# A change to a kernel

A Trainium2 kernel in raw Bass. Each change is traced through the code before it is run; then its result is given, and at the end why.

## The inputs

The reference program's inputs, by name, type and shape:

~~~text
x: float32 [128, 32, 128]
ctx_1024: float32 [128, 257, 128]
mask_BxSxS2_ik1: int32 [128, 32, 257]
L0_xattn_Wq: float32 [128, 128]
L0_xattn_bq: float32 [128]
L0_xattn_Wk: float32 [128, 128]
L0_xattn_bk: float32 [128]
L0_xattn_Wv: float32 [128, 128]
L0_xattn_bv: float32 [128]
L0_xattn_Wo: float32 [128, 128]
L0_xattn_bo: float32 [128]
L0_attn_w_q: float32 [128, 128]
L0_attn_w_k: float32 [128, 32]
L0_attn_w_v: float32 [128, 32]
L0_attn_w_o: float32 [128, 128]
L0_ffn_Wg: float32 [128, 8]
L0_ffn_W1: float32 [8, 128, 256]
L0_ffn_W2: float32 [8, 256, 128]
~~~

## The kernel

This version passes the check below. Parts that the changes do not touch are left out, as marked.

~~~python
from contextlib import ExitStack
import numpy as np
import concourse.bass as bass
from concourse import mybir
F32 = mybir.dt.float32
I32 = mybir.dt.int32
ALU = mybir.AluOpType
ACT = mybir.ActivationFunctionType
AX_X = mybir.AxisListType.X
P = 128
HD = 8
NG = 4
SQ = 32
BT = P // SQ
BIG = float(2.0 ** 100)
EPS = 1e-5
def shape_constants(B, S):
    c = np.arange(P)
    one = np.float32
    out = {}
    out["ident"] = np.eye(P, dtype=one)
    out["headmask"] = (((c % 32) // HD)[:, None] == np.arange(4)[None, :]).astype(one)
    out["ownhead"] = ((c // HD)[:, None] == np.arange(16)[None, :]).astype(one)
    out["groupmask"] = (np.arange(4)[:, None] == (c // 32)[None, :]).astype(one)
    out["quadmask"] = ((c // 32)[:, None] == np.arange(4)[None, :]).astype(one)
    f = (c % HD) % 4
    inv = (1.0 / np.float32(10000.0) ** (np.arange(4, dtype=one) * 2.0 / HD)).astype(one)
    ang = (np.arange(S, dtype=one)[None, :] * inv[f][:, None]).astype(one)
# ... lines 29 to 31 left out
    same = e[:, None] == e[None, :]
    out["same_expert"] = same.astype(one)
    out["earlier_tile"] = (same & (t[:, None] < t[None, :])).astype(one)
    out["rank"] = np.broadcast_to(8.0 - np.arange(8), (P, 8)).astype(one).copy()
    return out
_CONSTS = ["ident", "headmask", "ownhead", "groupmask", "quadmask", "rope", "same_expert", "earlier_tile", "rank"]
def perceiver_block(nc, x, ctx_in, mask, Wq, bq, Wk, bk, Wv, bv, Wo, bo,
                    w_q, w_k, w_v, w_o, Wg, W1, W2,
                    c_ident, c_head, c_own, c_group, c_quad, c_rope, c_same, c_earlier, c_rank, out):
    NB, S, D = x.shape
    S2 = ctx_in.shape[1]
    T = NB * S
    NT = T // P
    KC = (S2 - 1) // P
    E, F = Wg.shape[1], W1.shape[2]
    FC = F // P
    CAP = max(1, T // E)
    assert (D, S, NB % BT, S2 - KC * P, E) == (P, SQ, 0, 1, 8)
    SCALE = 1.0 / float(np.sqrt(np.float32(HD)))
    HALVES = NT // 16
    with ExitStack() as ctx:
        def sb(name, shape, dt=F32):
            return ctx.enter_context(nc.sbuf_tensor(name, shape, dt))
        def sem(name):
            return ctx.enter_context(nc.semaphore(name))
        psum = [ctx.enter_context(nc.psum_tensor(f"bank{i}", [P, 512], F32)) for i in range(8)]
        ident = sb("ident", [P, P])
        headmask = sb("headmask", [P, 4])
        ownhead = sb("ownhead", [P, 16])
        groupmask = sb("groupmask", [4, P])
        quadmask = sb("quadmask", [P, 4])
        rope = sb("rope", [P, 2, S])
        same = sb("same", [P, P])
        earlier = sb("earlier", [P, P])
        rank = sb("rank", [P, 8])
        wq_s = sb("wq_s", [P, P])
        wk_s = sb("wk_s", [P, P])
        wv_s = sb("wv_s", [P, P])
        wo_s = sb("wo_s", [P, P])
# ... lines 71 to 73 left out
        BROW = sb("BROW", [P, P])
# ... lines 75 to 84 left out
        X = sb("X", [P, NT, P])
        QT = sb("QT", [P, T])
        OT = sb("OT", [P, T])
        XTT = QT
# ... lines 89 to 93 left out
        RSUM = sb("RSUM", [P, NT, BT, NG])
        RIN = sb("RIN", [P, 4, NT, NG])
        xn = sb("xn", [P, 2, 4, P])
        xg = sb("xg", [P, 2, 512])
        CX = sb("CX", [P, BT, KC, P])
        CXE = sb("CXE", [1, BT, P])
        MK = sb("MK", [P, BT, S2], I32)
        MB = sb("MB", [P, BT, S2])
        CT = sb("CT", [P, 2, S2])
        KT = sb("KT", [P, 2, S2])
        VT = sb("VT", [P, BT, KC * P])
        VR = sb("VR", [4, BT, P])
        VE = sb("VE", [4, BT, P])
        QB = sb("QB", [P, BT, NG * 4, SQ])
        SM = sb("SM", [P, NG, S2])
        MN = sb("MN", [P, NG])
        PR = sb("PR", [P, 2, NG, S2])
        PT = sb("PT", [P, NG, KC * P])
        PTE = sb("PTE", [4, 2, P])
        OC = sb("OC", [P, 2, 2 * P])
        xt = sb("xt", [P, 4, P])
        TQ = sb("TQ", [P, 4, 4, P])
        QKR = sb("QKR", [P, 4, 2, P])
        QD = sb("QD", [P, 4, BT, 4, SQ])
        KB = sb("KB", [P, 4, BT, NG, SQ])
        VB = sb("VB", [P, 4, BT, NG, HD])
        SX = sb("SX", [P, 4, 16, SQ])
# ... lines 121 to 123 left out
        SP = sb("SP", [P, 4, BT, P])
        SO = sb("SO", [P, 4, P])
        RIE = xt
        OTN = SO
        PRB = sb("PRB", [P, NT, E])
        rmx = sb("rmx", [P, NT])
        PRT = sb("PRT", [P, HALVES, P])
# ... lines 131 to 138 left out
        SEL = sb("SEL", [P, NT, E])
        KEY = sb("KEY", [P, NT, E])
        RT = sb("RT", [P, NT, E])
        any_ = sb("any_", [P, NT])
        GATE = sb("GATE", [P, NT, E])
        HT = sb("HT", [P, 2, FC, 512])
        LATE = 2
        KEPT = [[OT[:, e * 512:(e + 1) * 512] for e in range(E)],
# ... lines 147 to 150 left out
        NLX = 4
# ... lines 152 to 164 left out
        brow_all = sem("brow_all")
        brow_sp = sem("brow_sp")
# ... lines 167 to 172 left out
        pe_s = sem("pe_s")
        pe_t = sem("pe_t")
        pe_a = sem("pe_a")
        ev_l = sem("ev_l")
        ev_k = sem("ev_k")
        ev_v = sem("ev_v")
        ev_t = sem("ev_t")
        ev_o = sem("ev_o")
# ... lines 181 to 186 left out
        dve_min = sem("dve_min")
        act_exp = sem("act_exp")
        pool_q = sem("pool_q")
# ... lines 190 to 254 left out
        def wait_reuse(eng, s, v):
            if not (isinstance(v, int) and v <= 0):
                eng.wait_ge(s, v)
        def pipeline(eng, stages, n, width, lags):
            def step(t, j):
                for lag, body in stages:
                    if not isinstance(t, int) or 0 <= t - lag < n:
                        body(t - lag, (j - lag) % width)
# ... lines 263 to 269 left out
            for t in range(max(fill, n - width), n + lags):
                step(t, t % width)
        def mm(o, l, r, start=True, stop=True):
            return nc.tensor.matmul(o, l, r, start=start, stop=stop, skip_group_check=True)
        def tr(o, i, n=P):
            return nc.tensor.transpose(o, i, ident[0:n, 0:n])
        small = [(wq_s, Wq), (wk_s, Wk), (wv_s, Wv), (wo_s, Wo), (ident, c_ident), (headmask, c_head), (ownhead, c_own),
                 (groupmask, c_group), (quadmask, c_quad), (same, c_same), (earlier, c_earlier),
                 (rank, c_rank), (sw_q, w_q), (sw_k, w_k), (sw_v, w_v), (wg_s, Wg)]
        NW = 16 * (len(small) + 6 + 3 + 1)
        @block.sync
        def _(sp):
            for j in range(NLX):
                n = NT // NLX
                sp.dma_start(X[:, j * n:(j + 1) * n, :], x_tiles[:, j * n:(j + 1) * n, :]).then_inc(ld_x[j], 16)
            def load_batch(i, b, first):
                if not first:
                    sp.wait_ge(pe_l, i * BT + (b - BT + 1))
                sp.dma_start(CX[:, b, :, :], ctx_in[bass.ds(i * BT + b, 1), 0:KC * P, :]
                             .rearrange("a (j p) c -> p (a j) c", p=P)).then_inc(ld_ctx[b], 16)
                sp.dma_start(CXE[0:1, b, :], ctx_in[bass.ds(i * BT + b, 1), KC * P, :]).then_inc(ld_ctx[b], 16)
                if not first:
                    sp.wait_ge(pool_m, i * BT + (b - BT + 1))
                for r in range(4):
                    sp.dma_start(MK[r * SQ:(r + 1) * SQ, b, :],
                                 mask[bass.ds(i * BT + b, 1), :, :].rearrange("a q k -> (a q) k"))\
                        .then_inc(ld_mask[b], 16)
# ... lines 297 to 303 left out
            def store(g):
                sp.dma_start(out_tiles[:, bass.ds(g * 4, 4), :], X[:, bass.ds(g * 4, 4), :]).then_inc(st_out, 16)
            for g in range(LATE):
                sp.wait_ge(f_late, (g + 1) * (4 * E))
# ... lines 308 to 313 left out
        def _(act):
# ... lines 315 to 327 left out
            def evac_x(u, h):
                act.wait_ge(n0_tr, u + 1)
                wait_reuse(act, n0_q, u - 1)
                nc.scalar.activation(xg[:, h, :], psum[h][:, :], ACT.Copy).then_inc(n0_xt, 1)
            def evac_q(u, h):
                act.wait_ge(n0_q, u + 1)
                nc.scalar.activation(QT[:, bass.ds(u * 512, 512)], psum[2 + h][:, :], ACT.Identity,
                                     bias=qbias[:, :], scale=-SCALE).then_inc(n0_qt, 1)
            act.wait_ge(n0_bias, 1)
            pipeline(act, [(0, evac_x), (1, evac_q)], NT // 4, 2, 2)
            def evac_ctx(n, b):
                act.wait_ge(pe_l, n + 1)
                nc.scalar.activation(CT[:, b % 2, :], psum[0][:, 0:S2], ACT.Copy).then_inc(ev_l, 1)
            def evac_k(n, b):
                act.wait_ge(pe_k, n + 1)
                nc.scalar.activation(KT[:, b % 2, :], psum[1][:, 0:S2], ACT.Identity,
                                     bias=bias[:, 1:2]).then_inc(ev_k, 1)
            def exp_group(n, i, b, g):
                act.wait_ge(dve_min, 4 * n + (g + 1))
                nc.scalar.activation(PR[:, b % 2, g, :], SM[:, g, :], ACT.Exp, bias=MN[:, g:g + 1], scale=-1.0,
                                     accum_out=RSUM[:, bass.ds(i, 1), b, g:g + 1].rearrange("p a g -> p (a g)"))\
                    .then_inc(act_exp, 1)
            def evac_last_key(m, b):
                act.wait_ge(pe_e, m + 1)
                nc.scalar.activation(PTE[:, b % 2, :], psum[1][0:4, 3 * P:4 * P], ACT.Copy).then_inc(ev_e, 1)
            def evac_values(n, b):
                act.wait_ge(pe_v, n + 1)
                nc.scalar.activation(VT[:, b, :], psum[0][:, 0:KC * P], ACT.Copy)
                nc.scalar.activation(VR[:, b, :], psum[0][0:4, KC * P:KC * P + P], ACT.Copy).then_inc(ev_w, 1)
            def evac_out(q, bank, first):
                act.wait_ge(pe_o, 2 * q + 2)
                if not first:
                    act.wait_ge(pool_o, q - 1)
                nc.scalar.activation(OC[:, bank % 2, :], psum[bank][:, 0:2 * P], ACT.Copy).then_inc(ev_o, 1)
            def batch(i, b, more, first_tile, second_tile=False):
                n = i * BT + b
                nb = (b + 1) % BT
                exp_group(n, i, b, 0)
                if more:
                    evac_ctx(n + 1, nb)
                exp_group(n, i, b, 1)
                if more:
                    evac_k(n + 1, nb)
                if b % 2 == 1 and (b == 3 or not first_tile):
                    evac_out(i * 2 + (b - 3) // 2, 6 + (b == 1), first_tile or (second_tile and b == 1))
                exp_group(n, i, b, 2)
                exp_group(n, i, b, 3)
                if not first_tile or b >= 1:
                    evac_last_key(n - 1, (b - 1) % BT)
                if more:
                    evac_values(n + 1, nb)
            nc.scalar.activation(warm[:, :], warm[:, :], ACT.Exp)
            evac_ctx(0, 0)
            evac_k(0, 0)
# ... lines 382 to 389 left out
            for b in range(BT):
                batch(NT - 1, b, b < BT - 1, False)
            evac_last_key(NB - 1, BT - 1)
            evac_out(NB // 2 - 1, 7, False)
            act.wait_ge(n1_std, 1)
            nc.scalar.activation(std[:, :], std[:, :], ACT.Sqrt).then_inc(n1_rstd, 1)
            nc.scalar.activation(warm[:, :], warm[:, :], ACT.Exp)
            def centre(t, j):
                wait_reuse(act, a_tr, t - 3)
                nc.scalar.activation(xn[:, 0, j, :], X[:, bass.ds(t, 1), :].rearrange("p a c -> p (a c)"), ACT.Identity,
                                     bias=shift[:, bass.ds(t, 1)], scale=rstd[:, bass.ds(t, 1)]).then_inc(a_xn, 1)
            def evac_xt(t, j):
                act.wait_ge(a_tr, t + 1)
                wait_reuse(act, a_v, t - 3)
                nc.scalar.activation(xt[:, j, :], psum[0][:, 0:P], ACT.Copy).then_inc(a_xt, 1)
            def exp_scores(t, j):
                act.wait_ge(a_sx, t + 1)
                nc.scalar.activation(SX[:, j, :, :], SX[:, j, :, :], ACT.Exp, scale=SCALE).then_inc(a_ex, 1)
            def evac_probs(t, j):
                act.wait_ge(a_pt, t + 1)
                wait_reuse(act, a_o, t - 3)
                nc.scalar.activation(SP[:, j, :, :].rearrange("p b k -> p (b k)"), psum[6][:, :],
                                     ACT.Copy).then_inc(a_sp, 1)
            def evac_o(t, j):
                act.wait_ge(a_o, t + 1)
                wait_reuse(act, a_wo, t - 3)
                nc.scalar.activation(SO[:, j, :], psum[7][:, 0:P], ACT.Copy).then_inc(a_so, 1)
            def own_values(t, j):
                act.wait_ge(a_v, t + 1)
                wait_reuse(act, a_o, t - 3)
                for g in range(NG):
                    rows = slice(g * 32, g * 32 + 32)
                    last = nc.scalar.activation(VB[rows, j, :, g, :],
                                                psum[1][rows, 0:P].rearrange("p (b k d) -> p b k d", b=BT, k=NG)
                                                [:, :, g, :], ACT.Copy)
                last.then_inc(a_vb, 1)
            def own_keys(t, j):
                act.wait_ge(a_qk, t + 1)
                wait_reuse(act, a_s, t - 3)
                for g in range(NG):
                    rows = slice(g * 32, g * 32 + 32)
                    last = nc.scalar.activation(KB[rows, j, :, g, :],
                                                QKR[rows, j, 1, :].rearrange("p (b k) -> p b k", b=BT), ACT.Copy)
                last.then_inc(a_kb, 1)
# ... lines 434 to 440 left out
            def evac_router(u, h):
                act.wait_ge(r_tr, u + 1)
                wait_reuse(act, r_lg, u - 1)
                nc.scalar.activation(xg[:, h, :], psum[h][:, :], ACT.Copy).then_inc(r_xt, 1)
                nc.scalar.activation(XTT[:, bass.ds(u * 512, 512)], psum[h][:, :], ACT.Copy).then_inc(r_xtt, 1)
# ... lines 446 to 449 left out
            def gelu(i, e):
                u = i * E + e
                for j in range(FC):
                    act.wait_ge(f_h, u * FC + (j + 1))
                    if j == 0 and not (isinstance(u, int) and u < 2):
                        act.wait_ge(f_y, u - 1)
                    nc.scalar.activation(HT[:, e % 2, j, :], psum[2 * (e % 2) + j][:, :], ACT.Gelu)\
                        .then_inc(f_g, 1)
            def keep(i, e):
                act.wait_ge(f_y, i * E + e + 1)
                nc.scalar.activation(KEPT[i][e], psum[4 + e % 2][:, :], ACT.Copy).then_inc(f_keep, 1)
            for u in range(LATE * E):
                gelu(u // E, u % E)
# ... lines 463 to 469 left out
        def _(pool):
# ... lines 471 to 477 left out
            def prepare(n, b, first):
                if not first:
                    pool.wait_ge(pe_s, 4 * n - 12)
                    pool.wait_ge(dve_min, 4 * n - 12)
                pool.wait_ge(ld_mask[b], 64 * (n // BT) + 64 if isinstance(n, int) else 16 * (n - b) + 64)
                nc.gpsimd.tensor_tensor(
                    QB[:, b, :, :],
                    QT[:, bass.ds(n * SQ, SQ)].rearrange("p (a q) -> p a q", a=1).broadcast_to([P, 16, SQ]),
                    ownhead[:, :].rearrange("p (a h) -> p h a", a=1).broadcast_to([P, 16, SQ]),
                    ALU.mult).then_inc(pool_q, 1)
                nc.gpsimd.tensor_scalar(MB[:, b, :], MK[:, b, :], 0.0, BIG, ALU.is_equal, ALU.mult)\
                    .then_inc(pool_m, 1)
            def last_key_values(m, b):
                pool.wait_ge(ev_w, m + 1)
                nc.gpsimd.tensor_tensor(VE[:, b, :], VR[:, b, :], groupmask[:, :], ALU.mult).then_inc(ev_v, 1)
            def keep_own(q, k):
                pool.wait_ge(ev_o, q + 1)
                own = OC[:, k, :].rearrange("p (s h q) -> p s h q", s=2, h=4)
                for s in range(2):
# ... lines 497 to 505 left out
            def tile(i):
                for b in range(BT):
                    n = i * BT + b
                    prepare(n, b, isinstance(i, int) and i == 0)
                    if not (isinstance(i, int) and n < 2):
                        last_key_values(n - 2, (b - 2) % BT)
                    if b % 2 == 1 and not (isinstance(i, int) and n < 5):
                        keep_own(i * 2 + (b - 5) // 2, int(b == 3))
            tile(0)
            pool.wait_ge(brow_sp, 1)
            nc.gpsimd.tensor_tensor(X[:, :, :], X[:, :, :],
                                    BROW[:, :].rearrange("p (a c) -> p a c", a=1).broadcast_to([P, NT, P]),
# ... lines 518 to 526 left out
            def spread(t, j):
                wait_reuse(pool, pe_r, t - 3)
                nc.gpsimd.tensor_copy(
                    RIE[:, j, :].rearrange("p (g k d) -> p g k d", g=NG, k=4),
                    RIN[:, :, bass.ds(t, 1), :].rearrange("p k a g -> p g k a")
                    .broadcast_to([P, NG, 4, HD])).then_inc(pool_r, 1)
            pipeline(pool, [(0, spread)], NT, 4, 4)
            def rotate(t, j):
                pool.wait_ge(a_tq, 2 * t + 2)
                wait_reuse(pool, a_s, t - 3)
                nc.gpsimd.tensor_tensor(QKR[:, j, :, :], TQ[:, j, 0::2, :], TQ[:, j, 1::2, :], ALU.add)\
                    .then_inc(a_qk, 1)
            def spread_queries(t, j):
                pool.wait_ge(a_qk, t + 1)
                nc.gpsimd.tensor_tensor(
                    QD[:, j, :, :, :],
                    QKR[:, j, 0, :].rearrange("p (b a q) -> p b a q", b=BT, a=1).broadcast_to([P, BT, 4, SQ]),
                    headmask[:, :].rearrange("p (a h c) -> p a h c", a=1, c=1).broadcast_to([P, BT, 4, SQ]),
                    ALU.mult).then_inc(a_qd, 1)
            def normalise_probs(t, j):
                pool.wait_ge(a_inv, t + 1)
                nc.gpsimd.tensor_tensor(
                    SX[:, j, :, :], SX[:, j, :, :],
                    sinv[:, j, :].rearrange("p (n a) -> p n a", a=1).broadcast_to([P, 16, SQ]),
                    ALU.mult).then_inc(a_pn, 1)
            pipeline(pool, [(2, rotate), (4, normalise_probs), (2, spread_queries)], NT, 4, 6)
        @block.tensor
        def _(pe):
# ... lines 555 to 559 left out
            def turn_norm(u, h):
                wait_reuse(pe, n0_xt, u - 1)
                for j in range(4):
                    pe.wait_ge(n0_xn, 4 * u + (j + 1))
                    last = tr(psum[h][:, j * P:(j + 1) * P], xn[:, h, j, :])
                last.then_inc(n0_tr, 1)
            def queries(u, h):
                pe.wait_ge(n0_xt, u + 1)
                wait_reuse(pe, n0_qt, u - 1)
                mm(psum[2 + h][:, :], wq_s[:, :], xg[:, h, :]).then_inc(n0_q, 1)
            pipeline(pe, [(0, turn_norm), (1, queries)], NT // 4, 2, 2)
            def ctx_transpose(n, i, b, first):
                pe.wait_ge(ld_ctx[b % BT], 32 * i + 32)
                if not first:
                    pe.wait_ge(ev_w, n)
                for j in range(KC):
                    tr(psum[0][:, j * P:(j + 1) * P], CX[:, b % BT, j, :])
                tr(psum[0][:, KC * P:S2], CXE[0:1, b % BT, :], 1).then_inc(pe_l, 1)
            def keys(n, b, first):
                pe.wait_ge(ev_l, n + 1)
                if not first:
                    pe.wait_ge(ev_k, n)
                wait_reuse(pe, ev_e, n - 2)
                mm(psum[1][:, 0:S2], wk_s[:, :], CT[:, b % 2, :]).then_inc(pe_k, 1)
            def values(n, b):
                pe.wait_ge(ev_l, n + 1)
                for j in range(KC):
                    mm(psum[0][:, j * P:(j + 1) * P], CT[:, b % 2, j * P:(j + 1) * P], wv_s[:, :])
                mm(psum[0][0:4, KC * P:KC * P + P], CT[:, b % 2, KC * P:S2].broadcast_to([P, 4]), wv_s[:, :])\
                    .then_inc(pe_v, 1)
            def energy(n, b, g, first):
                if g == 0:
                    pe.wait_ge(ev_k, n + 1)
                    pe.wait_ge(pool_q, n + 1)
                if not (first and g < 2):
                    pe.wait_ge(dve_min, 4 * n + (g - 1))
                mm(psum[2 + g % 2][:, 0:S2], QB[:, b, 4 * g:4 * g + 4, :].rearrange("p h q -> p (h q)"),
                   KT[:, b % 2, :]).then_inc(pe_s, 1)
            def turn(m, b, g, first):
                pe.wait_ge(act_exp, 4 * m + (g + 1))
                if not (first and g < 2):
                    pe.wait_ge(ev_t, 4 * m + (g - 1))
                bank = psum[4 + g % 2]
                for j in range(KC):
                    last = tr(bank[:, j * P:(j + 1) * P], PR[:, b % 2, g, j * P:(j + 1) * P])
                last.then_inc(pe_t, 1)
            def turn_last_key(m, b, more):
                pe.wait_ge(act_exp, 4 * m + 4)
                if more:
                    pe.wait_ge(ev_k, m + 3)
                tr(psum[1][0:4, 3 * P:4 * P], PR[:, b % 2, :, KC * P]).then_inc(pe_e, 1)
            def attend(m, b, wait_bank):
                pe.wait_ge(ev_t, 4 * m + 4)
                pe.wait_ge(ev_w, m + 1)
                if wait_bank is not None:
                    pe.wait_ge(ev_o, wait_bank)
                col = (b % 2) * P
                for j in range(KC):
                    for g in range(NG):
                        last = mm(psum[6 + b // 2][32 * g:32 * g + 32, col:col + P],
                                  VT[:, b, j * P + 32 * g:j * P + 32 * g + 32],
                                  PT[:, g, j * P:(j + 1) * P], start=(j == 0), stop=False)
                last.then_inc(pe_a, 1)
                pe.wait_ge(ev_e, m + 1)
                pe.wait_ge(ev_v, m + 1)
                mm(psum[6 + b // 2][:, col:col + P], VE[:, b, :], PTE[:, b % 2, :], start=False)\
                    .then_inc(pe_o, 1)
            def step(i, b, more):
                n = i * BT + b
                m, pb = n - 1, (b - 1) % BT
                start = isinstance(n, int) and n < BT
                prev = not (start and n < 1)
                nb, ni = (b + 1) % BT, i + (b + 1) // BT
                energy(n, b, 0, start and b == 0)
                if not (start and n < 2):
                    pair = i * 2 + (b - 2) // 2
                    wait_bank = pair - 1 if b % 2 == 0 and not (isinstance(n, int) and n < 6) else None
                    attend(n - 2, (b - 2) % BT, wait_bank)
                if prev:
                    turn(m, pb, 0, start and b == 1)
                energy(n, b, 1, start and b == 0)
                if prev:
                    turn(m, pb, 1, start and b == 1)
                if more:
                    ctx_transpose(n + 1, ni, nb, False)
                energy(n, b, 2, False)
                if prev:
                    turn(m, pb, 2, False)
                if more:
                    keys(n + 1, nb, False)
                energy(n, b, 3, False)
                if prev:
                    turn(m, pb, 3, False)
                    turn_last_key(m, pb, more)
                if more:
                    values(n + 1, nb)
            pe.wait_ge(n0_qt, NT // 4)
            ctx_transpose(0, 0, 0, True)
            keys(0, 0, True)
            values(0, 0)
            for i in range(2):
                for b in range(BT):
                    step(i, b, True)
            with pe.Fori(2, NT - 1) as i:
                for b in range(BT):
                    step(i, b, True)
            for b in range(BT):
                step(NT - 1, b, b < BT - 1)
            m = NB - 1
            attend(m - 1, BT - 2, NB // 2 - 2)
            for g in range(NG):
                turn(m, BT - 1, g, False)
            pe.wait_ge(ev_e, m)
            turn_last_key(m, BT - 1, False)
            attend(m, BT - 1, None)
            pe.wait_ge(ev_t, 4 * NB)
            pe.wait_ge(act_exp, 4 * NB)
            for k in range(4):
                for b in range(BT):
# ... lines 679 to 682 left out
            pe.wait_ge(dve_rs, 1)
            pe.wait_ge(ev_o, NB // 2)
            def turn_inverse(t, j):
                pe.wait_ge(pool_r, t + 1)
                wait_reuse(pe, dve_otn, t - 3)
                tr(psum[j][:, 0:P], RIE[:, j, :]).then_inc(pe_r, 1)
            def out_project(t, j):
                pe.wait_ge(dve_otn, t + 1)
                wait_reuse(pe, dve_x1, t - 3)
                mm(psum[4 + j][:, 0:P], OTN[:, j, :], wo_s[:, :]).then_inc(pe_x1, 1)
            pipeline(pe, [(0, turn_inverse), (1, out_project)], NT, 4, 4)
            pe.wait_ge(wqk_ok, 1)
            pe.wait_ge(dve_x1, NT)
            def turn_x(t, j):
                pe.wait_ge(a_xn, t + 1)
                wait_reuse(pe, a_xt, t)
                tr(psum[0][:, 0:P], xn[:, 0, j, :]).then_inc(a_tr, 1)
            def project(t, j):
                pe.wait_ge(a_xt, t + 1)
                wait_reuse(pe, a_tq, 2 * t - 2)
                for w in range(4):
                    last = mm(psum[2 + j % 2][:, w * P:(w + 1) * P], wqk[:, w, :], xt[:, j, :])
                last.then_inc(a_p, 1)
            def self_values(t, j):
                wait_reuse(pe, a_vb, t)
                for b in range(BT):
                    for g in range(4):
                        last = mm(psum[1][32 * g:32 * g + 32, 32 * b:32 * b + 32],
                                  xt[:, j, b * SQ:(b + 1) * SQ], sw_v[:, :])
                last.then_inc(a_v, 1)
            def scores(t, j):
                pe.wait_ge(a_kb, t + 1)
                pe.wait_ge(a_qd, t + 1)
                wait_reuse(pe, a_sx, t - 1)
                for b in range(BT):
                    last = mm(psum[4 + j % 2][:, b * P:(b + 1) * P],
                              QD[:, j, b, :, :].rearrange("p h q -> p (h q)"),
                              KB[:, j, b, :, :].rearrange("p h q -> p (h q)"))
                last.then_inc(a_s, 1)
            def turn_probs(t, j):
                pe.wait_ge(a_pn, t + 1)
                wait_reuse(pe, a_sp, t)
                for b in range(BT):
                    last = tr(psum[6][:, b * P:(b + 1) * P],
                              SX[:, j, 4 * b:4 * b + 4, :].rearrange("p n k -> p (n k)"))
                last.then_inc(a_pt, 1)
            def weigh_values(t, j):
                pe.wait_ge(a_sp, t + 1)
                pe.wait_ge(a_vb, t + 1)
                wait_reuse(pe, a_x2, t)
                for b in range(BT):
                    for g in range(4):
                        last = mm(psum[7][32 * g:32 * g + 32, b * SQ:(b + 1) * SQ],
                                  VB[:, j, b, :, :].rearrange("p h d -> p (h d)"),
                                  SP[:, j, b, g * SQ:(g + 1) * SQ])
                last.then_inc(a_o, 1)
            def project_out(t, j):
                pe.wait_ge(a_so, t + 1)
                mm(psum[7][:, P:2 * P], SO[:, j, :], sw_o[:, :]).then_inc(a_wo, 1)
# ... lines 742 to 744 left out
            def turn_router(u, h):
                wait_reuse(pe, r_xtt, u - 1)
                for j in range(4):
                    pe.wait_ge(r_xn, 4 * u + (j + 1))
                    last = tr(psum[h][:, j * P:(j + 1) * P], xn[:, h, j, :])
                last.then_inc(r_tr, 1)
            def logits(u, h):
                pe.wait_ge(r_xt, u + 1)
                wait_reuse(pe, r_cp, u - 1)
                for j in range(4):
                    last = mm(psum[2 + h][:, j * E:(j + 1) * E], xg[:, h, j * P:(j + 1) * P], wg_s[:, :])
                last.then_inc(r_lg, 1)
# ... lines 757 to 760 left out
            def hidden(i, e):
                u = i * E + e
                for j in range(FC):
                    if not (isinstance(u, int) and u < 2):
                        pe.wait_ge(f_g, (u - 2) * FC + (j + 1))
                    mm(psum[2 * (e % 2) + j][:, :], w1_s[:, e, j * P:(j + 1) * P],
                       XTT[:, bass.ds(i * 512, 512)]).then_inc(f_h, 1)
# ... lines 768 to 812 left out
            def group(i, more):
                hidden(i, 0)
                for e in range(E):
                    if e + 1 < E:
                        hidden(i, e + 1)
                    if more and e < more:
                        router_step(steps - more + e)
                    expand(i, e)
# ... lines 821 to 824 left out
        def _(dve):
            V = nc.vector
            chain = [0]
            def link(ins):
                chain[0] += 1
                ins.then_inc(dve_c, 1)
                dve.wait_ge(dve_c, chain[0])
# ... lines 832 to 846 left out
            def normalise(dst, src, tile):
                return V.tensor_scalar(dst, src,
                                       mv[:, bass.ds(tile, 1), 0], rstd[:, bass.ds(tile, 1)],
                                       ALU.subtract, ALU.mult)
# ... lines 851 to 864 left out
            def norm_queries(u, h):
                wait_reuse(dve, n0_tr, u - 1)
                for j in range(4):
                    t = u * 4 + j
                    normalise(xn[:, h, j, :], X[:, bass.ds(t, 1), :].rearrange("p a c -> p (a c)"), t)\
                        .then_inc(n0_xn, 1)
            pipeline(dve, [(0, norm_queries)], NT // 4, 2, 2)
            dve.wait_ge(brow_all, 1)
            V.tensor_copy(BROW[:, :], psum[5][:, 0:P]).then_inc(brow_sp, 1)
            qv = sw_q[:, :].rearrange("p (h a f) -> p h a f", h=NG * 4, a=2)
            kv = sw_k[:, :].rearrange("p (k g a f) -> p k g a f", k=NG, g=1, a=2)
# ... lines 876 to 883 left out
            def mask_min(n, b, g, first):
                dve.wait_ge(pe_s, 4 * n + (g + 1))
                if g == 0:
                    dve.wait_ge(pool_m, n + 1)
                if not first:
                    dve.wait_ge(act_exp, 4 * n + (g - 3))
                V.memset(waited[:, g:g + 1], 0.0)
                V.tensor_tensor_reduce(SM[:, g, :], psum[2 + g % 2][:, 0:S2], MB[:, b, :], 1.0, float(3e38),
                                       ALU.add, ALU.min, MN[:, g:g + 1]).then_inc(dve_min, 1)
            def evac_turned(m, g, first):
                dve.wait_ge(pe_t, 4 * m + (g + 1))
                if not first:
                    dve.wait_ge(pe_a, m)
                V.tensor_copy(PT[:, g, :], psum[4 + g % 2][:, 0:KC * P]).then_inc(ev_t, 1)
            def batch(i, b):
                n = i * BT + b
                m = n - 1
                start = isinstance(n, int)
                if not (start and n < 2):
                    evac_turned(n - 2, 3, start and n == 2)
                for g in range(NG):
                    mask_min(n, b, g, start and n == 0)
                    if g < 3 and not (start and n < 1):
                        evac_turned(m, g, start and m == 0)
            for b in range(BT):
                batch(0, b)
            with dve.Fori(1, NT) as i:
                for b in range(BT):
                    batch(i, b)
            evac_turned(NB - 2, 3, False)
            for g in range(NG):
                evac_turned(NB - 1, g, False)
            dve.wait_ge(pe_rs, 1)
            for k in range(4):
                last = V.reciprocal(RIN[:, k, :, :].rearrange("p i g -> p (i g)"), psum[k][:, 0:NT * NG])
            last.then_inc(dve_rs, 1)
            dve.wait_ge(pool_o, NB // 2)
            dve.wait_ge(x_biased, 1)
            def normalise_out(t, j):
                dve.wait_ge(pe_r, t + 1)
                wait_reuse(dve, pe_x1, t - 3)
                V.tensor_tensor(OTN[:, j, :], OT[:, bass.ds(t * P, P)], psum[j][:, 0:P],
                                ALU.mult).then_inc(dve_otn, 1)
            def cross_residual(t, j):
                dve.wait_ge(pe_x1, t + 1)
                xi = X[:, bass.ds(t, 1), :].rearrange("p a c -> p (a c)")
                V.tensor_tensor(xi, xi, psum[4 + j][:, 0:P], ALU.add).then_inc(dve_x1, 1)
            def cross_statistics(t, j):
                dve.wait_ge(dve_x1, t + 1)
                V.bn_stats(stats[:, bass.ds(t, 1), :].rearrange("p a s -> p (a s)"),
                           X[:, bass.ds(t, 1), :].rearrange("p a c -> p (a c)")).then_inc(dve_st1, 1)
            pipeline(dve, [(0, normalise_out), (2, cross_residual), (3, cross_statistics)], NT, 4, 4)
            dve.wait_ge(dve_st1, 2 * NT)
            moments_to_rstd(n1_std, n1_rstd, n1_shift)
            def rotary(t, j):
                dve.wait_ge(a_p, t + 1)
                wait_reuse(dve, a_qk, t - 3)
                for w in range(2):
                    V.tensor_tensor(
                        TQ[:, j, w::2, :].rearrange("p w (b s) -> p w b s", b=BT),
                        psum[2 + j % 2][:, :].rearrange("p (w b s) -> p w b s", w=4, b=BT)[:, w::2],
                        rope[:, w, :].rearrange("p (c d s) -> p c d s", c=1, d=1)
                        .broadcast_to([P, 2, BT, SQ]), ALU.mult).then_inc(a_tq, 1)
            def shift_scores(t, j):
                dve.wait_ge(a_s, t + 1)
                V.tensor_reduce(smx[:, j, :], psum[4 + j % 2][:, :].rearrange("p (n k) -> p n k", n=16), AX_X,
                                ALU.max).then_inc(a_mx, 1)
                wait_reuse(dve, a_pt, t - 3)
                dve.wait_ge(a_mx, t + 1)
                V.tensor_tensor(SX[:, j, :, :], psum[4 + j % 2][:, :].rearrange("p (n k) -> p n k", n=16),
                                smx[:, j, :].rearrange("p (n a) -> p n a", a=1).broadcast_to([P, 16, SQ]),
                                ALU.subtract).then_inc(a_sx, 1)
            def sum_probs(t, j):
                dve.wait_ge(a_ex, t + 1)
                V.tensor_reduce(ssum[:, j, :], SX[:, j, :, :], AX_X, ALU.add).then_inc(a_sum, 1)
            def invert_sums(t, j):
                dve.wait_ge(a_sum, t + 1)
                V.reciprocal(sinv[:, j, :], ssum[:, j, :]).then_inc(a_inv, 1)
            def residual(t, j):
                dve.wait_ge(a_wo, t + 1)
                xi = X[:, bass.ds(t, 1), :].rearrange("p a c -> p (a c)")
                V.tensor_tensor(xi, xi, psum[7][:, P:2 * P], ALU.add).then_inc(a_x2, 1)
            def statistics(t, j):
                dve.wait_ge(a_x2, t + 1)
                V.bn_stats(stats[:, bass.ds(t, 1), :].rearrange("p a s -> p (a s)"),
                           X[:, bass.ds(t, 1), :].rearrange("p a c -> p (a c)")).then_inc(a_st, 1)
# ... lines 970 to 973 left out
            def norm_router(u, h):
                wait_reuse(dve, r_tr, u - 1)
                for j in range(4):
                    t = u * 4 + j
                    normalise(xn[:, h, j, :], X[:, bass.ds(t, 1), :].rearrange("p a c -> p (a c)"), t)\
                        .then_inc(r_xn, 1)
            def keep_logits(u, h):
                dve.wait_ge(r_lg, u + 1)
                V.tensor_copy(PRB[:, bass.ds(u * 4, 4), :].rearrange("p i e -> p (i e)"),
                              psum[2 + h][:, 0:4 * E]).then_inc(r_cp, 1)
            pipeline(dve, [(0, norm_router), (2, keep_logits)], NT // 4, 2, 2)
            dve.wait_ge(r_cp, NT // 4)
            def over_experts(v):
                return v.rearrange("p (i a) -> p i a", a=1).broadcast_to([P, NT, E])
# ... lines 988 to 995 left out
            def bit_next(bit):
                return (1 << bit) >> 1
# ... lines 998 to 1046 left out
            def add(i, e, outputs, done):
                for t in range(4):
                    xi = X[:, bass.ds(i * 4 + t, 1), :].rearrange("p a c -> p (a c)")
                    V.scalar_tensor_tensor(xi, outputs[:, t * P:(t + 1) * P],
                                           GATE[:, bass.ds(i * 4 + t, 1), e], xi, ALU.mult, ALU.add)\
                        .then_inc(done, 1)
            def add_next(i, e):
                u = i * E + e
                dve.wait_ge(f_y, u + 1)
                if e:
                    dve.wait_ge(f_x, 4 * (u - LATE * E))
                add(i, e, psum[4 + e % 2], f_x)
# ... lines 1059 to 1068 left out
_INS = ["x", "ctx_1024", "mask_BxSxS2_ik1", "L0_xattn_Wq", "L0_xattn_bq", "L0_xattn_Wk", "L0_xattn_bk",
        "L0_xattn_Wv", "L0_xattn_bv", "L0_xattn_Wo", "L0_xattn_bo", "L0_attn_w_q", "L0_attn_w_k",
        "L0_attn_w_v", "L0_attn_w_o", "L0_ffn_Wg", "L0_ffn_W1", "L0_ffn_W2"]
def kernel(**inputs):
# ... lines 1073 to 1076 left out
    for name in _INS:
        a = np.ascontiguousarray(inputs[name])
        arrays["in_" + name] = a
        args.append(nc.dram_tensor("in_" + name, a.shape, mybir.dt.from_np(a.dtype), kind="ExternalInput").ap())
    B, S, D = inputs["x"].shape
    table = shape_constants(B, S)
    for name in _CONSTS:
        a = np.ascontiguousarray(table[name])
        arrays["const_" + name] = a
        args.append(nc.dram_tensor("const_" + name, a.shape, F32, kind="ExternalInput").ap())
    args.append(nc.dram_tensor("out", (B, S, D), F32, kind="ExternalOutput").ap())
# ... lines 1088 to 1091 left out
~~~

## The check

Each version is built for the chip and then run in the instruction-level simulator with its race detector on. The run must end, and the outputs must be finite and agree with the reference within bounds. A version can fail by a data race, a semaphore race, a deadlock, NaN or inf, wrong values, a read of memory that it has not written, or a refusal by the build. The simulator fills memory that was never written with NaN and refuses most reads of bytes that still belong to an earlier tile.

## Change 1, to the kernel above

~~~diff
--- before.py
+++ after.py
@@ -20,9 +20,7 @@
     out = {}
     out["ident"] = np.eye(P, dtype=one)
     out["headmask"] = (((c % 32) // HD)[:, None] == np.arange(4)[None, :]).astype(one)
-    out["ownhead"] = ((c // HD)[:, None] == np.arange(16)[None, :]).astype(one)
     out["groupmask"] = (np.arange(4)[:, None] == (c // 32)[None, :]).astype(one)
-    out["quadmask"] = ((c // 32)[:, None] == np.arange(4)[None, :]).astype(one)
     f = (c % HD) % 4
     inv = (1.0 / np.float32(10000.0) ** (np.arange(4, dtype=one) * 2.0 / HD)).astype(one)
     ang = (np.arange(S, dtype=one)[None, :] * inv[f][:, None]).astype(one)
@@ -34,10 +32,10 @@
     out["earlier_tile"] = (same & (t[:, None] < t[None, :])).astype(one)
     out["rank"] = np.broadcast_to(8.0 - np.arange(8), (P, 8)).astype(one).copy()
     return out
-_CONSTS = ["ident", "headmask", "ownhead", "groupmask", "quadmask", "rope", "same_expert", "earlier_tile", "rank"]
+_CONSTS = ["ident", "headmask", "groupmask", "rope", "same_expert", "earlier_tile", "rank"]
 def perceiver_block(nc, x, ctx_in, mask, Wq, bq, Wk, bk, Wv, bv, Wo, bo,
                     w_q, w_k, w_v, w_o, Wg, W1, W2,
-                    c_ident, c_head, c_own, c_group, c_quad, c_rope, c_same, c_earlier, c_rank, out):
+                    c_ident, c_head, c_group, c_rope, c_same, c_earlier, c_rank, out):
     NB, S, D = x.shape
     S2 = ctx_in.shape[1]
     T = NB * S
@@ -57,9 +55,7 @@
         psum = [ctx.enter_context(nc.psum_tensor(f"bank{i}", [P, 512], F32)) for i in range(8)]
         ident = sb("ident", [P, P])
         headmask = sb("headmask", [P, 4])
-        ownhead = sb("ownhead", [P, 16])
         groupmask = sb("groupmask", [4, P])
-        quadmask = sb("quadmask", [P, 4])
         rope = sb("rope", [P, 2, S])
         same = sb("same", [P, P])
         earlier = sb("earlier", [P, P])
@@ -104,11 +100,11 @@
         VT = sb("VT", [P, BT, KC * P])
         VR = sb("VR", [4, BT, P])
         VE = sb("VE", [4, BT, P])
-        QB = sb("QB", [P, BT, NG * 4, SQ])
+        QB = sb("QB", [P, BT, 4, SQ])
         SM = sb("SM", [P, NG, S2])
         MN = sb("MN", [P, NG])
         PR = sb("PR", [P, 2, NG, S2])
-        PT = sb("PT", [P, NG, KC * P])
+        PT = sb("PT", [P, 2, NG, KC * P])
         PTE = sb("PTE", [4, 2, P])
         OC = sb("OC", [P, 2, 2 * P])
         xt = sb("xt", [P, 4, P])
@@ -273,8 +269,8 @@
             return nc.tensor.matmul(o, l, r, start=start, stop=stop, skip_group_check=True)
         def tr(o, i, n=P):
             return nc.tensor.transpose(o, i, ident[0:n, 0:n])
-        small = [(wq_s, Wq), (wk_s, Wk), (wv_s, Wv), (wo_s, Wo), (ident, c_ident), (headmask, c_head), (ownhead, c_own),
-                 (groupmask, c_group), (quadmask, c_quad), (same, c_same), (earlier, c_earlier),
+        small = [(wq_s, Wq), (wk_s, Wk), (wv_s, Wv), (wo_s, Wo), (ident, c_ident), (headmask, c_head),
+                 (groupmask, c_group), (same, c_same), (earlier, c_earlier),
                  (rank, c_rank), (sw_q, w_q), (sw_k, w_k), (sw_v, w_v), (wg_s, Wg)]
         NW = 16 * (len(small) + 6 + 3 + 1)
         @block.sync
@@ -354,28 +350,28 @@
                 act.wait_ge(pe_v, n + 1)
                 nc.scalar.activation(VT[:, b, :], psum[0][:, 0:KC * P], ACT.Copy)
                 nc.scalar.activation(VR[:, b, :], psum[0][0:4, KC * P:KC * P + P], ACT.Copy).then_inc(ev_w, 1)
-            def evac_out(q, bank, first):
+            def evac_out(q, half, first):
                 act.wait_ge(pe_o, 2 * q + 2)
                 if not first:
                     act.wait_ge(pool_o, q - 1)
-                nc.scalar.activation(OC[:, bank % 2, :], psum[bank][:, 0:2 * P], ACT.Copy).then_inc(ev_o, 1)
+                nc.scalar.activation(OC[:, half, :], psum[6][:, half * 2 * P:(half + 1) * 2 * P], ACT.Copy)\
+                    .then_inc(ev_o, 1)
             def batch(i, b, more, first_tile, second_tile=False):
                 n = i * BT + b
                 nb = (b + 1) % BT
                 exp_group(n, i, b, 0)
+                exp_group(n, i, b, 1)
                 if more:
                     evac_ctx(n + 1, nb)
-                exp_group(n, i, b, 1)
+                exp_group(n, i, b, 2)
+                exp_group(n, i, b, 3)
+                if b % 2 == 1 and (b == 3 or not first_tile):
+                    evac_out(i * 2 + (b - 3) // 2, int(b == 1), first_tile or (second_tile and b == 1))
                 if more:
                     evac_k(n + 1, nb)
-                if b % 2 == 1 and (b == 3 or not first_tile):
-                    evac_out(i * 2 + (b - 3) // 2, 6 + (b == 1), first_tile or (second_tile and b == 1))
-                exp_group(n, i, b, 2)
-                exp_group(n, i, b, 3)
+                    evac_values(n + 1, nb)
                 if not first_tile or b >= 1:
                     evac_last_key(n - 1, (b - 1) % BT)
-                if more:
-                    evac_values(n + 1, nb)
             nc.scalar.activation(warm[:, :], warm[:, :], ACT.Exp)
             evac_ctx(0, 0)
             evac_k(0, 0)
@@ -390,7 +386,7 @@
             for b in range(BT):
                 batch(NT - 1, b, b < BT - 1, False)
             evac_last_key(NB - 1, BT - 1)
-            evac_out(NB // 2 - 1, 7, False)
+            evac_out(NB // 2 - 1, 1, False)
             act.wait_ge(n1_std, 1)
             nc.scalar.activation(std[:, :], std[:, :], ACT.Sqrt).then_inc(n1_rstd, 1)
             nc.scalar.activation(warm[:, :], warm[:, :], ACT.Exp)
@@ -482,8 +478,8 @@
                 pool.wait_ge(ld_mask[b], 64 * (n // BT) + 64 if isinstance(n, int) else 16 * (n - b) + 64)
                 nc.gpsimd.tensor_tensor(
                     QB[:, b, :, :],
-                    QT[:, bass.ds(n * SQ, SQ)].rearrange("p (a q) -> p a q", a=1).broadcast_to([P, 16, SQ]),
-                    ownhead[:, :].rearrange("p (a h) -> p h a", a=1).broadcast_to([P, 16, SQ]),
+                    QT[:, bass.ds(n * SQ, SQ)].rearrange("p (a q) -> p a q", a=1).broadcast_to([P, 4, SQ]),
+                    headmask[:, :].rearrange("p (a h) -> p h a", a=1).broadcast_to([P, 4, SQ]),
                     ALU.mult).then_inc(pool_q, 1)
                 nc.gpsimd.tensor_scalar(MB[:, b, :], MK[:, b, :], 0.0, BIG, ALU.is_equal, ALU.mult)\
                     .then_inc(pool_m, 1)
@@ -587,42 +583,43 @@
                     mm(psum[0][:, j * P:(j + 1) * P], CT[:, b % 2, j * P:(j + 1) * P], wv_s[:, :])
                 mm(psum[0][0:4, KC * P:KC * P + P], CT[:, b % 2, KC * P:S2].broadcast_to([P, 4]), wv_s[:, :])\
                     .then_inc(pe_v, 1)
-            def energy(n, b, g, first):
-                if g == 0:
-                    pe.wait_ge(ev_k, n + 1)
-                    pe.wait_ge(pool_q, n + 1)
-                if not (first and g < 2):
-                    pe.wait_ge(dve_min, 4 * n + (g - 1))
-                mm(psum[2 + g % 2][:, 0:S2], QB[:, b, 4 * g:4 * g + 4, :].rearrange("p h q -> p (h q)"),
-                   KT[:, b % 2, :]).then_inc(pe_s, 1)
-            def turn(m, b, g, first):
-                pe.wait_ge(act_exp, 4 * m + (g + 1))
-                if not (first and g < 2):
-                    pe.wait_ge(ev_t, 4 * m + (g - 1))
-                bank = psum[4 + g % 2]
-                for j in range(KC):
-                    last = tr(bank[:, j * P:(j + 1) * P], PR[:, b % 2, g, j * P:(j + 1) * P])
+            def energies(n, b, first):
+                pe.wait_ge(ev_k, n + 1)
+                pe.wait_ge(pool_q, n + 1)
+                for g in range(NG):
+                    rows = slice(32 * g, 32 * g + 32)
+                    if not first:
+                        pe.wait_ge(dve_min, 4 * n + (g - 3))
+                    mm(psum[2 + g][:, 0:S2], QB[rows, b, :, :].rearrange("p h q -> p (h q)"),
+                       KT[rows, b % 2, :]).then_inc(pe_s, 1)
+            def turn(m, b, half, first):
+                pe.wait_ge(act_exp, 4 * m + (2 * half + 2))
+                if not first:
+                    pe.wait_ge(ev_t, 2 * m + half)
+                for k in range(2):
+                    for j in range(KC):
+                        col = (k * KC + j) * P
+                        last = tr(psum[7][:, col:col + P], PR[:, b % 2, 2 * half + k, j * P:(j + 1) * P])
                 last.then_inc(pe_t, 1)
             def turn_last_key(m, b, more):
                 pe.wait_ge(act_exp, 4 * m + 4)
                 if more:
                     pe.wait_ge(ev_k, m + 3)
                 tr(psum[1][0:4, 3 * P:4 * P], PR[:, b % 2, :, KC * P]).then_inc(pe_e, 1)
-            def attend(m, b, wait_bank):
-                pe.wait_ge(ev_t, 4 * m + 4)
+            def attend(m, b, pairs_out):
+                pe.wait_ge(ev_t, 2 * m + 2)
                 pe.wait_ge(ev_w, m + 1)
-                if wait_bank is not None:
-                    pe.wait_ge(ev_o, wait_bank)
-                col = (b % 2) * P
+                if pairs_out is not None:
+                    pe.wait_ge(ev_o, pairs_out)
                 for j in range(KC):
                     for g in range(NG):
-                        last = mm(psum[6 + b // 2][32 * g:32 * g + 32, col:col + P],
+                        last = mm(psum[6][32 * g:32 * g + 32, b * P:(b + 1) * P],
                                   VT[:, b, j * P + 32 * g:j * P + 32 * g + 32],
-                                  PT[:, g, j * P:(j + 1) * P], start=(j == 0), stop=False)
+                                  PT[:, b % 2, g, j * P:(j + 1) * P], start=(j == 0), stop=False)
                 last.then_inc(pe_a, 1)
                 pe.wait_ge(ev_e, m + 1)
                 pe.wait_ge(ev_v, m + 1)
-                mm(psum[6 + b // 2][:, col:col + P], VE[:, b, :], PTE[:, b % 2, :], start=False)\
+                mm(psum[6][:, b * P:(b + 1) * P], VE[:, b, :], PTE[:, b % 2, :], start=False)\
                     .then_inc(pe_o, 1)
             def step(i, b, more):
                 n = i * BT + b
@@ -630,49 +627,40 @@
                 start = isinstance(n, int) and n < BT
                 prev = not (start and n < 1)
                 nb, ni = (b + 1) % BT, i + (b + 1) // BT
-                energy(n, b, 0, start and b == 0)
-                if not (start and n < 2):
-                    pair = i * 2 + (b - 2) // 2
-                    wait_bank = pair - 1 if b % 2 == 0 and not (isinstance(n, int) and n < 6) else None
-                    attend(n - 2, (b - 2) % BT, wait_bank)
-                if prev:
-                    turn(m, pb, 0, start and b == 1)
-                energy(n, b, 1, start and b == 0)
-                if prev:
-                    turn(m, pb, 1, start and b == 1)
+                energies(n, b, start and n == 0)
                 if more:
                     ctx_transpose(n + 1, ni, nb, False)
-                energy(n, b, 2, False)
                 if prev:
-                    turn(m, pb, 2, False)
+                    turn(m, pb, 0, start and m == 0)
+                if not (start and n < 2):
+                    attend(n - 2, (b - 2) % BT, i * 2 + (b - 2) // 2 if b % 2 == 0 and not start else None)
                 if more:
                     keys(n + 1, nb, False)
-                energy(n, b, 3, False)
                 if prev:
-                    turn(m, pb, 3, False)
-                    turn_last_key(m, pb, more)
+                    turn(m, pb, 1, False)
                 if more:
                     values(n + 1, nb)
+                if prev:
+                    turn_last_key(m, pb, more)
             pe.wait_ge(n0_qt, NT // 4)
             ctx_transpose(0, 0, 0, True)
             keys(0, 0, True)
             values(0, 0)
-            for i in range(2):
-                for b in range(BT):
-                    step(i, b, True)
-            with pe.Fori(2, NT - 1) as i:
+            for b in range(BT):
+                step(0, b, True)
+            with pe.Fori(1, NT - 1) as i:
                 for b in range(BT):
                     step(i, b, True)
             for b in range(BT):
                 step(NT - 1, b, b < BT - 1)
             m = NB - 1
-            attend(m - 1, BT - 2, NB // 2 - 2)
-            for g in range(NG):
-                turn(m, BT - 1, g, False)
+            turn(m, BT - 1, 0, False)
+            attend(m - 1, BT - 2, NB // 2 - 1)
+            turn(m, BT - 1, 1, False)
             pe.wait_ge(ev_e, m)
             turn_last_key(m, BT - 1, False)
             attend(m, BT - 1, None)
-            pe.wait_ge(ev_t, 4 * NB)
+            pe.wait_ge(ev_t, 2 * NB)
             pe.wait_ge(act_exp, 4 * NB)
             for k in range(4):
                 for b in range(BT):
@@ -888,31 +876,29 @@
                 if not first:
                     dve.wait_ge(act_exp, 4 * n + (g - 3))
                 V.memset(waited[:, g:g + 1], 0.0)
-                V.tensor_tensor_reduce(SM[:, g, :], psum[2 + g % 2][:, 0:S2], MB[:, b, :], 1.0, float(3e38),
+                V.tensor_tensor_reduce(SM[:, g, :], psum[2 + g][:, 0:S2], MB[:, b, :], 1.0, float(3e38),
                                        ALU.add, ALU.min, MN[:, g:g + 1]).then_inc(dve_min, 1)
-            def evac_turned(m, g, first):
-                dve.wait_ge(pe_t, 4 * m + (g + 1))
-                if not first:
-                    dve.wait_ge(pe_a, m)
-                V.tensor_copy(PT[:, g, :], psum[4 + g % 2][:, 0:KC * P]).then_inc(ev_t, 1)
+            def evac_turned(m, b, half, first):
+                dve.wait_ge(pe_t, 2 * m + (half + 1))
+                if half == 0 and not first:
+                    dve.wait_ge(pe_a, m - 1)
+                V.tensor_copy(PT[:, b % 2, 2 * half:2 * half + 2, :].rearrange("p g k -> p (g k)"),
+                              psum[7][:, :]).then_inc(ev_t, 1)
             def batch(i, b):
                 n = i * BT + b
-                m = n - 1
                 start = isinstance(n, int)
-                if not (start and n < 2):
-                    evac_turned(n - 2, 3, start and n == 2)
                 for g in range(NG):
                     mask_min(n, b, g, start and n == 0)
-                    if g < 3 and not (start and n < 1):
-                        evac_turned(m, g, start and m == 0)
+                if not (start and n < 1):
+                    for half in range(2):
+                        evac_turned(n - 1, (b - 1) % BT, half, start and n < 3)
             for b in range(BT):
                 batch(0, b)
             with dve.Fori(1, NT) as i:
                 for b in range(BT):
                     batch(i, b)
-            evac_turned(NB - 2, 3, False)
-            for g in range(NG):
-                evac_turned(NB - 1, g, False)
+            for half in range(2):
+                evac_turned(NB - 1, BT - 1, half, False)
             dve.wait_ge(pe_rs, 1)
             for k in range(4):
                 last = V.reciprocal(RIN[:, k, :, :].rearrange("p i g -> p (i g)"), psum[k][:, 0:NT * NG])
~~~

### Trace

**Step 1. The hunks in order.**
- Tables: `ownhead` and `quadmask` leave `shape_constants`, `_CONSTS`, the parameters, the buffers and `small`. `NW` shrinks through `len(small)`.
- Buffers: `QB` becomes [P, BT, 4, SQ]; `PT` gains a factor of 2.
- ACT: `evac_out` reads halves of `psum[6]`; the order inside `batch` changes.
- Pool: `prepare` multiplies by `headmask` over 4 slots.
- PE: `energies` issues four K=32 matmuls into banks 2..5; `turn` packs two groups into bank 7; `attend` uses only bank 6; waits change; `step` is reordered and `Fori` starts at 1.
- DVE: `mask_min` reads `psum[2 + g]`; `evac_turned` copies a whole bank 7 and counts 2 per batch.

**Step 2. Removed constants.** The parameter list and `_CONSTS` lose the same two places, so positions still match. The only printed compute use of `ownhead` was `prepare`; `quadmask` has no printed use beyond its load. The part of the code left out is not guessed at. Space: `QB` falls by 4·12·32·4 = 6144 bytes per partition and `PT` grows by 4·256·4 = 4096 bytes, so the total falls.

**Step 3. Does the K=32 energy compute the same thing?** Before, head 4g+h kept rows c with c//8 == 4g+h, all inside rows 32g..32g+31. Now `headmask` keeps (c%32)//8 == h and `QB[rows...]` with `KT[rows...]` contracts only rows 32g..32g+31. The sums are equal. Operands start at 0/32/64/96, which are row tile positions. The Trainium skill's PSUM page warns that different row tiles must not write one bank at the same time; the four go to banks 2, 3, 4 and 5, so they do not meet each other.

**Step 4. Reuse of banks 2..5 in steady state.** `pe.wait_ge(dve_min, 4 * n + (g - 3))`: for n=1, g=0 this is 1, which `mask_min(0, 0)` gives; for n=1, g=3 it is 4. The last reader of each bank is always covered. At n=0 there is no wait on `dve_min`.

**Step 5. Who used banks 2..5 before `energies(0)`?** Banks 2 and 3 held `queries`; `pe.wait_ge(n0_qt, NT // 4)` covers ACT's reads. Bank 5 is different: DVE runs

`dve.wait_ge(brow_all, 1)`
`V.tensor_copy(BROW[:, :], psum[5][:, 0:P]).then_inc(brow_sp, 1)`

after its `norm_queries` pipeline. Formerly the first PE write to bank 5 in this phase was `turn(0, 0, 1)`, behind `act_exp` >= 2, hence behind `dve_min`, which DVE raises after that copy. Now `energies(0, 0, True)` with g=3 writes `psum[5][:, 0:257]`. Question: does anything put the copy before that write?

**Step 6. The chain into `energies(0)`.** PE's printed waits after `queries` are `n0_qt`, `ld_ctx`, `ev_l`, `ev_k` and `pool_q`.
- `n0_qt` comes from ACT `evac_q`, from PE, from DVE `n0_xn`. Those increments precede the copy on DVE; they do not follow it.
- `ev_l` and `ev_k` come from ACT evacuations waiting on `pe_l` and `pe_k`.
- `pool_q` comes from `prepare(0)`; Pool's printed `pool.wait_ge(brow_sp, 1)` stands after `tile(0)`.
- A hidden wait on `brow_sp` at the head of PE could not exist: DVE `norm_queries(2)` needs `n0_tr` >= 1 from PE before DVE reaches the copy. The same goes for ACT's head: `KEPT` slices `OT` to 8·512 columns, so T >= 4096 and NT//4 >= 8; `norm_queries(4)` needs `n0_tr` >= 3, for which `turn_norm(2)` needs `n0_xt` >= 1 from ACT.
- Pool's lines before `prepare` are left out; a wait there on `brow_sp` is not shown.

No printed edge runs from the copy to the write. In time the copy probably comes well earlier, but that is not an order. A PE write and a VectorE read of one bank also fall under the skill's PSUM rule that two engines on one bank and quadrant must be semaphore-guarded.

**Step 7. Bank 7 and `PT`.** `turn(0, 0, half 0)` is first and waits only for `act_exp` >= 2. Half 1 waits `ev_t` >= 1. For m=1: half 0 waits 2, half 1 waits 3. Each equals the previous copy. `evac_turned(m, half 0)` waits `pe_a` >= m-1, so `attend(m-2)`, which read the same `PT[b % 2]`, has finished its `PT` reads; m=0 and m=1 have no earlier reader. The first flag `n < 3` with m=n-1 skips m=0 and 1, and m=2 waits `pe_a` >= 1. Closed.

**Step 8. Bank 6 and accumulation bits.** A `start` clears bits over the whole bank in a quadrant. `attend(2)` at n=4 waits `ev_o` >= 1, so pair 0 is complete and read. At n=6 `attend(4)` waits `ev_o` >= 2. An odd m clears only completed columns of its neighbour, whose last-key matmul was issued before it and PE writes land in issue order. The tail waits NB/2-1, which the last `b == 3` batch gives. `OC` halves: b=3 gives q=2i, half 0; b=1 gives q=2i-1, half 1; `keep_own` keeps k=1 for odd q.

**Step 9. Deadlock.** Trip n=5: PE issues `energies(5)`, the transpose, `turn(4, 0)`, `attend(3)`, `keys(6)`, `turn(4, 1)`, `values(6)`, `turn_last_key(4)`. ACT does four exps from `energies(5)`, then `evac_ctx(6)`, `evac_out(1)` needing `attend(3)`, `evac_k(6)`, `evac_values(6)`, `evac_last_key(4)`, in PE's order. `attend(3)` needs `ev_e` 4 from ACT batch 4 and `ev_v` 4 from Pool trip 5. DVE `evac_turned(4)` follows `mask_min(5)`. No cycle appears. The last trip has `more` False and `turn_last_key` follows directly; `ev_e` m is waited on before the final one.

**Step 10. Other reuse.** `PR[b % 2]`: `exp_group(n)` follows `energies(n)`, issued after `turn_last_key(n-2)`; PE completes in order. `KT` and `PTE` are protected likewise. The row sums reuse banks 0..3 after `act_exp` 4·NB, which covers the bank reads by `mask_min`.

**Step 11. Forecast.** The steady loop closes in counts and values. The prologue does not: `energies(0)` at g=3 overwrites bank 5 with no printed edge after DVE's `BROW` copy. The race detector is expected to report this conflict first; a hidden Pool wait is the main way it could be ordered.

Verdict before the run: it fails with a data race (chance of passing: 12 in 100).

### Result

The version failed with a data race.

~~~text
PsumBankConflict: PSUM bank conflict (core 0): PE WRITE(bank5) and the earlier DVE READ(bank5) both use PSUM bank 5, partitions 0-31, and nothing orders them: the earlier instruction is DVE instruction #78 and engine PE is only synchronized with DVE instructions through #77.
Prior Instruction I-5356 : DVE TensorCopy wait:S[brow_all]>=1 out=[dt.float32@BROW_set:[[128, 128], [1, 128]]] in=[dt.float32@bank5_set:[[512, 128], [1, 128]]]  update:S[brow_sp]++1
Current Instruction I-2174 :  PE Matmult out=[dt.float32@bank5_set:[[512, 128], [1, 257]]] in=[dt.float32@KT_set+49344:[[514, 32], [1, 257]], dt.float32@QB_set+49152:[[512, 32], [1, 128]]] start_tensor_calc=True stop_tensor_calc=True tile_size=(32, 128) tile_position=(96, 0)  update:S[pe_s]++1
~~~

## Trying a fix

Steps 5 and 6 found this fault. I-5356 is the `BROW` copy, DVE #78; I-2174 is `energies(0)` at g=3, writing bank 5 from row tile 96. PE is ordered only through DVE #77, so it must wait for `brow_sp` before the first `step`.

~~~diff
--- before.py
+++ after.py
@@ -647,4 +647,5 @@
             keys(0, 0, True)
             values(0, 0)
+            pe.wait_ge(brow_sp, 1)
             for b in range(BT):
                 step(0, b, True)
~~~

The copy raises `brow_sp` on completion, so the wait orders the DVE read before every write of `energies(0)`. DVE needs nothing from PE's first `step` to reach the copy, so no cycle is expected. Bank 7's first `turn` already follows `act_exp`, hence `dve_min` and the DVE prologue. No buffer grows. The remaining risk is a second race or semaphore race that the first one hid, since the schedule is largely new. Chance of passing: 86 in 100.

The patched version passed the check.

The run confirms that ordering PE behind the `BROW` copy clears the check; the patched version was not run on a chip. It cures the fault and keeps the whole change. The wait also holds the writes to banks 2, 3 and 4 in `energies(0)`, which do not need it. A narrower place is just before the g=3 matmul of the first trip. The lines that raise `brow_all` are left out, so the printed code alone does not show that the wait makes no cycle; the run ended, which shows it for this kernel in the simulator.

## Why change 1 failed

The deciding rule is in the Trainium skill's PSUM page: accesses by two engines to one bank and quadrant must be ordered. In the passing kernel the first energies used banks 2 and 3, and the first of the attention loop's writes to bank 5 was `turn(0, 0, 1)`, behind `act_exp`.

On a chip nothing arbitrates; an overlap raises `PSUM_COLLISION` and can corrupt the read, and a write that lands earlier would replace the data for `BROW`. Whether the timing would meet is not run.

The trace in hindsight. The forecast was right, by the right cause. Steps 5 and 6 decided it: the earlier user of bank 5, then the absence of an edge from the copy to the g=3 write.

Step 9 is false in one detail. It has ACT do four exps and then `evac_ctx(6)`, but the changed `batch` puts `evac_ctx` between `exp_group` 1 and `exp_group` 2; no cycle arises from that order either.

The doubt in step 6 about a hidden Pool wait is settled by the message: no such wait ordered the copy before the write. The patched version differs by the one wait and passed, so the run bears out the conclusions of steps 7 to 10 in the simulator.

To carry over. When a change moves a matmul's output to another PSUM bank, find the last earlier accesses to that bank by other engines, reads and writes alike, also those before the loop, and an ordering that covers them. A prologue flag that skips the reuse wait is sound for the loop's own accesses, since no earlier trip exists; it says nothing of the phase before.
